# A change to a kernel

A Trainium2 kernel in raw Bass for eight cores. Each change is traced through the code before it is run; then its result is given, and at the end why.

## The inputs

From the reference program:

~~~python
kernel_name = 'mk_seq_preln_d1_jaxref_2048_bbc73f'
def setup_inputs(seed: int = 0):
    np.random.seed(seed)
    _w = jnp.asarray
    def _L0_attn_setup():
        import jax, jax.numpy as jnp
        import numpy as np
        B, T, D_IN, D_OUT = (2, 2048, 2048, 2048)
        N_HEADS, N_KV_HEADS = (32, 8)
        HEAD_DIM = D_OUT // N_HEADS
        N_REP = N_HEADS // N_KV_HEADS
        ROPE_BASE = 10000.0
        def _rope_freqs(head_dim, length, base=ROPE_BASE):
            theta = 1.0 / base ** (jnp.arange(0, head_dim, 2, dtype=jnp.float32) / head_dim)
            pos = jnp.arange(length, dtype=jnp.float32)
            freqs = jnp.outer(pos, theta)
            return (jnp.cos(freqs), jnp.sin(freqs))
        def _apply_rope(x, cos, sin):
            half = x.shape[-1] // 2
            x1, x2 = (x[..., :half], x[..., half:])
            c = cos[None, None, :, :]
            s = sin[None, None, :, :]
            return jnp.concatenate([x1 * c - x2 * s, x2 * c + x1 * s], axis=-1)
        key = jax.random.key(seed)
        ks = jax.random.split(key, 5)
        scale = 1.0 / np.sqrt(D_IN)
        return {'x': jax.random.normal(ks[0], (B, T, D_IN), dtype=jnp.float32), 'Wq': jax.random.normal(ks[1], (D_IN, D_OUT), dtype=jnp.float32) * scale, 'Wk': jax.random.normal(ks[2], (D_IN, N_KV_HEADS * HEAD_DIM), dtype=jnp.float32) * scale, 'Wv': jax.random.normal(ks[3], (D_IN, N_KV_HEADS * HEAD_DIM), dtype=jnp.float32) * scale, 'Wo': jax.random.normal(ks[4], (D_OUT, D_OUT), dtype=jnp.float32) * scale}
    _L0_attn_in = _L0_attn_setup()
    def _L0_ffn_setup():
        import jax, jax.numpy as jnp
        import numpy as np
        SEQ, BS, D, F, E = (1024, 2, 2048, 2048, 8)
        key = jax.random.key(seed)
        ks = jax.random.split(key, 8)
        s = 0.02
        return {'hidden_states': jax.random.normal(ks[0], (SEQ, BS, D), jnp.float32), 'router_w': jax.random.normal(ks[1], (D, E), jnp.float32) * s, 'gate_w': jax.random.normal(ks[2], (E, D, F), jnp.float32) * s, 'up_w': jax.random.normal(ks[3], (E, D, F), jnp.float32) * s, 'down_w': jax.random.normal(ks[4], (E, F, D), jnp.float32) * s, 'shared_gate_w': jax.random.normal(ks[5], (D, F), jnp.float32) * s, 'shared_up_w': jax.random.normal(ks[6], (D, F), jnp.float32) * s, 'shared_down_w': jax.random.normal(ks[7], (F, D), jnp.float32) * s}
    _L0_ffn_in = _L0_ffn_setup()
    _d = {
        "L0_attn_x": _L0_attn_in["x"],
        "L0_attn_Wq": _L0_attn_in["Wq"],
        "L0_attn_Wk": _L0_attn_in["Wk"],
        "L0_attn_Wv": _L0_attn_in["Wv"],
        "L0_attn_Wo": _L0_attn_in["Wo"],
        "L0_ffn_router_w": _L0_ffn_in["router_w"],
        "L0_ffn_gate_w": _L0_ffn_in["gate_w"],
        "L0_ffn_up_w": _L0_ffn_in["up_w"],
        "L0_ffn_down_w": _L0_ffn_in["down_w"],
        "L0_ffn_shared_gate_w": _L0_ffn_in["shared_gate_w"],
        "L0_ffn_shared_up_w": _L0_ffn_in["shared_up_w"],
        "L0_ffn_shared_down_w": _L0_ffn_in["shared_down_w"],
    }
    _x0 = _d["L0_attn_x"]
    _d["L0_attn_x"] = jax.random.normal(jax.random.fold_in(jax.random.key(seed), 1), (2, 4096, 2048), dtype=_x0.dtype)
    del _x0
    return _d
~~~

## The kernel

This version passes the check below. Parts that the changes do not touch are left out, as marked.

~~~python
import contextlib
import numpy as np
import ml_dtypes
import concourse.bass as bass
import concourse.mybir as mybir
from concourse.bass_utils import run_bass_kernel_spmd
F32 = mybir.dt.float32
BF16 = mybir.dt.bfloat16
AF = mybir.ActivationFunctionType
ALU = mybir.AluOpType
AX = mybir.AxisListType
BFNP = ml_dtypes.bfloat16
I32 = mybir.dt.int32
U8 = mybir.dt.uint8
D = 2048
T = 4096
NT = 1024
NDC = 16
NBLK = 8
BT = 512
NPAIR = 16
LAG = 3
NP = 6
KB = 1024
NE = 8
NSB = 15
NSL = NSB * 128
NC1 = 16
NC2 = 8
XLATE = 3
NU = 4
class Mem:
    def __init__(self, nc):
        def din(name, shape, dtype):
            return nc.dram_tensor(name, shape, dtype, kind="ExternalInput").ap()
        self.d_xbt = din("xbt", [D, T], F32)
        self.d_xot = din("xot", [D, NT], F32)
        self.d_wq = din("wq_l", [16, 128, 16, 128], F32)
        self.d_wk = din("wk_l", [128, 16, 512], F32)
        self.d_wv = din("wv_l", [128, 16, 512], F32)
        self.d_wo = din("wo_l", [4, 128, 16, 512], F32)
        self.d_rw = din("rw_l", [128, 128], F32)
        self.d_xtok = din("xtok", [NT, D], F32)
        self.d_wgu = din("wgu_l", [NE, NC1, 128, 4096], F32)
        self.d_wdn = din("wdn_l", [NE, NC2, 128, 4096], F32)
        self.d_sgu = din("sgu_l", [NC1, 128, 4096], F32)
        self.d_sdn = din("sdn_l", [NC2, 128, 4096], F32)
        self.d_id = din("identf", [128, 128], F32)
        self.d_idb = din("identb", [128, 128], BF16)
        self.d_ltri = din("ltri", [128, 128], BF16)
        self.d_tok = din("tokid", [128, 16], I32)
        self.d_rt = din("rotT", [128, 128], BF16)
        self.d_ck = din("crepk", [128, T], BF16)
        self.d_sk = din("srepk", [128, T], BF16)
        self.d_cq = din("crepq", [128, NT], BF16)
        self.d_sq = din("srepq", [128, NT], BF16)
        self.d_msk = din("cmask", [128, 64], BF16)
        self.d_cn = din("consts", [128, 40], F32)
        self.d_y = nc.dram_tensor("y", [NT, D], F32, kind="ExternalOutput").ap()
        def dram(name, shape, dtype):
            return nc.dram_tensor(name, shape, dtype, kind="Internal").ap()
        self.d_xln = dram("xln_dram", [NT, D], BF16)
        self.d_x1 = dram("x1_dram", [128, NC2 * 8 * 256], F32)
        self.d_res = dram("res_dram", [128, NC2 * 8 * 256], F32)
        self.d_slot = dram("slot_dram", [NSL, 2], I32)
        self.d_yc = [dram(f"yc_dram{c}", [NSL, 256], F32) for c in range(NC2)]
        base = (nc.sbuf_base + 31) // 32 * 32
        R0 = base
        R2 = R0 + 32 * KB
        R1 = R2 + 32 * KB
        R3 = R1 + 33 * KB
        R5 = R3 + 32 * KB
        RES = R5 + 13 * KB
        assert RES + 64 * KB <= nc.sbuf_base + nc.sbuf_bytes_remaining
        def at(name, shape, dtype, off):
            return nc.alloc_sbuf_tensor_at(name, shape, dtype, offset=off).ap()
        self.k_sb = at("k_sb", [128, 4 * T], BF16, R0)
        self.v_sb = at("v_sb", [128, 32 * 768], BF16, RES)
        self.xown = [at(f"xown{i}", [128, NDC * 512], BF16, R2 + 16 * KB * i) for i in range(2)]
        self.ctx_sb = at("ctx_sb", [128, NDC * NT], BF16, R3)
        cur = [R5]
        def r5(name, shape, dtype):
            off = (cur[0] + 31) // 32 * 32
            cur[0] = off + shape[1] * (2 if dtype == BF16 else 4)
            assert cur[0] <= R5 + 13 * KB
            return at(name, shape, dtype, off)
        self.consts = r5("consts_sb", [128, 40], F32)
        self.ident = r5("ident_sb", [128, 128], F32)
# ... lines 89 to 128 left out
        self.wo_sb = [at("wo_sb0", [128, NDC * 512], BF16, R2),
                      at("wo_sb1", [128, NDC * 512], BF16, R2 + 16 * KB),
                      at("wo_sb2", [128, NDC * 512], BF16, R0 + 16 * KB),
                      at("wo_sb3", [128, NDC * 512], BF16, RES + 48 * KB)]
        self.xt = [at(f"xt{i}", [128, D], F32, RES + 8 * KB * i) for i in range(3)]
        self.xln = [at(f"xln{i}", [128, D], BF16, W8 + 4 * KB * i) for i in range(2)]
        self.xlnT = at("xlnT", [128, NDC * NT], BF16, R1)
        SM = RES + 24 * KB
        self.bst = at("bst", [128, 24], F32, SM)
        self.mv = at("mv", [128, 2], F32, SM + 128)
        self.sd2 = at("sd2", [128, 1], F32, SM + 160)
        self.nmr = at("nmr", [128, 1], F32, SM + 192)
        self.w8 = at("w8", [128, 8], F32, SM + 224)
        self.mx8 = at("mx8", [128, 1], F32, SM + 256)
        self.cnt = at("cnt", [128, 64], F32, SM + 320)
        self.off = at("off", [128, 72], F32, SM + 640)
        self.nb = at("nb", [128, 8], F32, SM + 960)
        self.bs = at("bs", [128, 8], F32, SM + 1024)
        self.rk = at("rk", [128, 64], F32, SM + 1088)
        self.sl8 = at("sl8", [128, 8], F32, SM + 1408)
        self.ebf = at("ebf", [128, 16], F32, SM + 1472)
        self.places = at("places", [128, 64 * KB], U8, R0)
        self.ring = [self.places[:, 8 * KB * p:8 * KB * (p + 1)].bitcast(BF16) for p in range(8)]
        self.hsT = at("hsT", [128, NC1 * NT], BF16, R3)
        self.s1 = [at("s1_0", [128, 512], BF16, R1 + 32 * KB), r5("s1_1", [128, 512], BF16)]
        self.stg = [at(f"stg{i}", [128, 1024], F32, R1 + 4 * KB * i) for i in range(NU)]
        self.xsT = at("xsT", [128, NDC * NSL], BF16, RES)
        self.xrow = at("xrow", [128, D], BF16, RES + 60 * KB)
        self.hT = at("hT", [128, NC1 * NSL], BF16, R1)
        self.sl = [at(f"sl{i}", [128, 128], F32, W8 + 512 * i) for i in range(4)]
        self.h = [at(f"h{i}", [128, 128], BF16, W8 + 2 * KB + 256 * i) for i in range(4)]
        self.yst = [at(f"yst{i}", [128, 5 * 256], F32, RES + 5 * KB * i) for i in range(3)]
        self.yg = [at(f"yg{i}", [128, 8 * 256], F32, RES + 16 * KB + 8 * KB * i) for i in range(2)]
        self.rs = [at(f"rs{i}", [128, 8 * 256], F32, RES + 32 * KB + 8 * KB * i) for i in range(2)]
        with contextlib.ExitStack() as st:
            def ps(name, shape):
                return st.enter_context(nc.psum_tensor(name, shape, F32)).ap()
            self.ps_k = [ps(f"ps_k{i}", [128, 512]) for i in range(2)]
            self.ps_v = [ps(f"ps_v{i}", [128, 512]) for i in range(2)]
            self.ps_r = [ps(f"ps_r{i}", [128, 512]) for i in range(2)]
            self.ps_sum = ps("ps_sum", [128, 512])
            self.ps_ssq = ps("ps_ssq", [128, 512])
        with contextlib.ExitStack() as st:
            def ps(name, shape):
                return st.enter_context(nc.psum_tensor(name, shape, F32)).ap()
            self.ps_sc = [ps(f"ps_sc{i}", [128, 1024]) for i in range(2)]
            self.ps_ca = ps("ps_ca", [128, 512])
            self.ps_cb = ps("ps_cb", [128, 512])
            self.ps_q = [ps(f"ps_q{i}", [128, 512]) for i in range(2)]
        with contextlib.ExitStack() as st:
            def ps(name, shape, dtype=F32):
                return st.enter_context(nc.psum_tensor(name, shape, dtype)).ap()
            self.ps_w = [ps(f"ps_w{i}", [128, 512]) for i in range(4)]
            self.ps_t = [ps(f"ps_t{i}", [128, 1024], BF16) for i in range(2)]
            self.ps_l = [ps(f"ps_l{i}", [128, 512]) for i in range(2)]
class Sems:
    NAMES = (
        "cn id rt msk ck wk wv x0 x1 x2 init dch "
        "sm sq ssq xc var sd rc kp ka kr kt kd vp ve "
        "wq0 wq1 qp qa qr q34 sc ex mk av cev cs "
        "k2 zero zs wo0 wo1 wo2 wo3 xi0 xi1 xi2 wm xa st rt2 rs2 xl tt xt0 xt1 "
        "x1s0 x1s1 x1s2 xls0 xls1 lg lgr oh rkp scr slt slf eb rwl rwc sca slr xr "
        "si hh da ul0 ul1 ul2 ul3 us0 us1 us2 us3 "
        "rg0 rg1 rg2 rg3 rg4 rg5 rg6 rg7 bk es ev tt2 dmm hv ye ys0 ys1 ys2 "
        "ga0 ga1 rl0 rl1 fa yo0 yo1"
    ).split()
    def __init__(self, nc):
        self.at = {n: nc.alloc_semaphore("s_" + n) for n in self.NAMES}
    def __getitem__(self, name):
        return self.at[name]
def gp_program(e, m, S):
    for n in range(NBLK + 2):
        if n == 1:
            e.dma_start(out=m.wk_sb.rearrange("p (c m) -> p c m", c=NDC), in_=m.d_wk).then_inc(S["wk"], 16)
            e.dma_start(out=m.wv_sb.rearrange("p (c m) -> p c m", c=NDC), in_=m.d_wv).then_inc(S["wv"], 16)
        if n >= 3:
            e.wait_ge(S["vp"], 4 * (n - 2))
        src = m.d_xbt[:, n * BT:(n + 1) * BT] if n < NBLK else m.d_xot[:, (n - NBLK) * BT:(n - NBLK + 1) * BT]
        e.dma_start(out=m.xring[(n + 1) % 3].rearrange("p (c t) -> p c t", c=NDC),
                    in_=src.rearrange("(c p) t -> p c t", p=128)).then_inc(S[f"x{(n + 1) % 3}"], 16)
    e.dma_start(out=m.rw_sb, in_=m.d_rw).then_inc(S["rwl"], 16)
    e.wait_ge(S["vp"], 4 * NBLK)
    for pair in range(NPAIR):
        if pair >= 2:
            e.wait_ge(S["qp"], 2 * (pair - 1))
        e.dma_start(out=m.wqslab[pair % 2].rearrange("p (c m) -> p c m", c=NDC),
                    in_=m.d_wq[pair]).then_inc(S[f"wq{pair % 2}"], 16)
        if pair == 11:
            e.wait_ge(S["sc"], 48 * 8)
            load_wo(e, m, S, 2)
    e.wait_ge(S["qp"], 2 * NPAIR - 1)
    load_wo(e, m, S, 0)
    e.wait_ge(S["qp"], 2 * NPAIR)
    load_wo(e, m, S, 1)
    e.wait_ge(S["cs"], 2 * NPAIR)
    load_wo(e, m, S, 3)
    def shared(k):
        src = m.d_sgu[k] if k < NC1 else m.d_sdn[k - NC1]
        e.dma_start(out=m.ring[k % 8], in_=src).then_inc(S[f"rg{k % 8}"], 16)
    e.wait_ge(S["sc"], 48 * NPAIR)
    shared(0)
    shared(1)
    e.wait_ge(S["wm"], 32)
    for k in range(2, 8):
        shared(k)
    e.wait_ge(S["slt"], 1)
    e.wait_ge(S["scr"], 1)
    e.wait_ge(S["zs"], 16)
    for i in range(8):
        e.indirect_dma_start(m.d_slot, bass.IndirectOffsetOnAxis(ap=m.idx[:, i:i + 1], axis=0),
                             m.pair_sb[:, 2 * i:2 * i + 2], None).then_inc(S["sca"], 16)
    e.wait_ge(S["slr"], 16)
    e.wait_ge(S["xls0"], 64)
    e.wait_ge(S["xls1"], 64)
    for j in range(3):
        e.wait_ge(S[f"x1s{j}"], (48, 48, 32)[j])
    def rows(b):
        if b >= 1:
            e.wait_ge(S["tt"], 16 + 2 * b)
        e.indirect_dma_start(m.xrow, None, m.d_xln,
                             bass.IndirectOffsetOnAxis(ap=m.slot_sb[:, 2 * b:2 * b + 1], axis=0)
                             ).then_inc(S["xr"], 16)
    rows(0)
    for k in range(NC1):
        e.wait_ge(S["rwc"], 2 * (k + 1))
        shared(8 + k)
        if 1 <= k - XLATE + 1 < NSB:
            rows(k - XLATE + 1)
    for b in range(NC1 - XLATE + 1, NSB):
        rows(b)
    for cc in range(NC1 + NC2):
        for ex in range(NE):
            if cc == 0:
                e.wait_ge(S["dmm"], 8 * (ex + 1))
            else:
                e.wait_ge(S["bk"], NSB * (cc - 1) + ex + 8)
            src = m.d_wgu[ex, cc] if cc < NC1 else m.d_wdn[ex, cc - NC1]
            e.dma_start(out=m.ring[ex], in_=src).then_inc(S[f"rg{ex}"], 16)
        if cc > NC1:
            gather_rows(e, m, S, cc - NC1 - 1)
    gather_rows(e, m, S, NC2 - 1)
def load_wo(e, m, S, dc):
    e.dma_start(out=m.wo_sb[dc].rearrange("p (c n) -> p c n", c=NDC), in_=m.d_wo[dc]).then_inc(S[f"wo{dc}"], 16)
def gather_rows(e, m, S, c):
    for j in range(3):
        e.wait_ge(S[f"ys{j}"], 16 * (c + 1))
    if c >= 2:
        e.wait_ge(S[f"yo{c % 2}"], 16 * (c // 2))
    else:
        e.wait_ge(S["bk"], NSB * NC1)
    for i in range(8):
        e.indirect_dma_start(m.yg[c % 2][:, i * 256:(i + 1) * 256], None, m.d_yc[c],
                             bass.IndirectOffsetOnAxis(ap=m.idx[:, i:i + 1], axis=0)
                             ).then_inc(S[f"ga{c % 2}"], 16)
def sp_program(e, m, S):
    e.dma_start(out=m.consts, in_=m.d_cn).then_inc(S["cn"], 16)
    e.dma_start(out=m.ident, in_=m.d_id).then_inc(S["id"], 16)
    e.dma_start(out=m.rt_sb, in_=m.d_rt).then_inc(S["rt"], 16)
# ... lines 287 to 290 left out
    for n in range(NBLK + 2):
        if n >= 1:
            e.wait_ge(S["rc"], n)
        if n < NBLK:
            cs, sn = m.d_ck[:, n * BT:(n + 1) * BT], m.d_sk[:, n * BT:(n + 1) * BT]
        else:
            cs, sn = m.d_cq[:, (n - NBLK) * BT:(n - NBLK + 1) * BT], m.d_sq[:, (n - NBLK) * BT:(n - NBLK + 1) * BT]
        e.dma_start(out=m.ck_sb, in_=cs).then_inc(S["ck"], 16)
        e.dma_start(out=m.sk_sb, in_=sn).then_inc(S["ck"], 16)
    e.wait_ge(S["zero"], 1)
    e.dma_start(out=m.d_slot.rearrange("(b p) k -> p b k", p=128),
                in_=m.slot_sb.rearrange("p (b k) -> p b k", k=2)).then_inc(S["zs"], 16)
    e.wait_ge(S["av"], 48 * NPAIR)
    x1v = m.d_x1.rearrange("p (q i f) -> p q i f", q=NC2, i=8)
    def tile_in(i):
        e.dma_start(out=m.xt[i % 3], in_=m.d_xtok[i * 128:(i + 1) * 128, :]).then_inc(S[f"xi{i % 3}"], 16)
    for i in range(3):
        tile_in(i)
    for i in range(8):
        e.wait_ge(S["xa"], 4 * (i + 1))
        e.dma_start(out=x1v[:, :, i, :], in_=m.xt[i % 3].rearrange("p (q f) -> p q f", q=NC2)
                    ).then_inc(S[f"x1s{i % 3}"], 16)
        e.wait_ge(S["xl"], i + 1)
# ... lines 314 to 323 left out
    def half_in(u):
        e.dma_start(out=m.stg[u % NU], in_=m.d_x1[:, u * 1024:(u + 1) * 1024]).then_inc(S[f"ul{u % NU}"], 16)
# ... lines 326 to 333 left out
    for j in range(NU):
        e.wait_ge(S[f"us{j}"], 64)
    e.wait_ge(S["bk"], NSB * NC1)
    yv = m.d_y.rearrange("(i p) d -> p i d", p=128)
    def result(c):
        e.wait_ge(S["fa"], c + 1)
        e.dma_start(out=yv[:, :, c * 256:(c + 1) * 256], in_=m.yg[c % 2].rearrange("p (i f) -> p i f", i=8)
                    ).then_inc(S[f"yo{c % 2}"], 16)
    for c in range(NC2):
        if c >= 2:
            e.wait_ge(S["fa"], c - 1)
        e.dma_start(out=m.rs[c % 2], in_=m.d_res[:, c * 2048:(c + 1) * 2048]).then_inc(S[f"rl{c % 2}"], 16)
        for j in range(3):
            e.wait_ge(S["ye"], NSB * c + 5 * (j + 1))
            e.dma_start(out=m.d_yc[c].rearrange("(b p) f -> p b f", p=128)[:, 5 * j:5 * j + 5, :],
                        in_=m.yst[j].rearrange("p (b f) -> p b f", b=5)).then_inc(S[f"ys{j}"], 16)
        if c >= 1:
            result(c - 1)
    result(NC2 - 1)
    e.wait_ge(S["yo0"], 64)
    e.wait_ge(S["yo1"], 64)
def pe_program(e, m, S):
    def mm(out, lhsT, rhs, start, stop):
        return e.matmul(out, lhsT, rhs, start=start, stop=stop, skip_group_check=True)
    def sums(n):
        xb = m.xring[(n + 1) % 3]
        e.wait_ge(S[f"x{(n + 1) % 3}"], 16 * (n // 3 + 1))
        if n >= 1:
            e.wait_ge(S["xc"], n)
        for c in range(NDC):
            i = mm(m.ps_sum, m.ones_w, xb[:, c * BT:(c + 1) * BT], c == 0, c == NDC - 1)
        i.then_inc(S["sm"], 1)
    def squares(n):
        e.wait_ge(S["sq"], n + 1)
        if n >= 1:
            e.wait_ge(S["var"], n)
        for c in range(NDC):
            i = mm(m.ps_ssq, m.ones_w, m.xsq[:, c * BT:(c + 1) * BT], c == 0, c == NDC - 1)
        i.then_inc(S["ssq"], 1)
    def rotate(k):
        e.wait_ge(S["ka"], k + 1)
        if k >= 2:
            e.wait_ge(S["kt"], k - 1)
        mm(m.ps_r[k % 2], m.rt_sb, m.ka_t[k % 2], True, True).then_inc(S["kr"], 1)
    e.wait_ge(S["init"], 1)
    e.wait_ge(S["rt"], 16)
# ... lines 380 to 411 left out
    def q_part(pair, th, c):
        if c == 0:
            if th == 0:
                e.wait_ge(S[f"wq{pair % 2}"], 16 * (pair // 2 + 1))
            if pair >= 1:
                e.wait_ge(S["q34"], 2 * (pair - 1) + th + 1)
        i = mm(m.ps_q[th], m.wqslab[pair % 2][:, c * 128:(c + 1) * 128],
               m.xown[th][:, c * 512:(c + 1) * 512], c == 0, c == NDC - 1)
        if c == NDC - 1:
            i.then_inc(S["qp"], 1)
    def q_rotate(pair, th):
        e.wait_ge(S["qa"], 2 * pair + th + 1)
        mm(m.ps_q[th], m.rt_sb, m.qa, True, True).then_inc(S["qr"], 1)
    e.wait_ge(S["kd"], 4 * NBLK)
    e.wait_ge(S["ve"], 4 * NBLK)
# ... lines 427 to 432 left out
    for pair in range(NPAIR):
        kch = (3 - pair // 4) * T
        qs = m.qslot[pair % 2]
        for qb in range(2):
# ... lines 437 to 440 left out
            for g in range(nk + LAG):
                if g < nk:
                    lo = max(0, 32 * g - 512 * qb)
                    sc = m.ps_sc[n_sc % 2]
                    if n_sc >= 2:
                        e.wait_ge(S["ex"], n_sc - 1)
                    mm(sc[:, lo:512], m.k_sb[0:64, kch + g * 128: kch + (g + 1) * 128],
                       qs[0:64, qb * 512 + lo:(qb + 1) * 512], True, True)
                    mm(sc[:, 512 + lo:1024], m.k_sb[64:128, kch + g * 128: kch + (g + 1) * 128],
                       qs[64:128, qb * 512 + lo:(qb + 1) * 512], True, True).then_inc(S["sc"], 1)
                    n_sc += 1
                a = g - LAG
                if a >= 0:
                    lo = max(0, 32 * a - 512 * qb)
                    P = m.pslot[(first + a) % NP]
# ... lines 456 to 458 left out
                    else:
                        e.wait_ge(S["ex"], first + a + 1)
                    if a == 0 and blk >= 1:
                        e.wait_ge(S["cev"], blk)
                    v0 = a * 768 + (pair // 4) * 192
                    mm(m.ps_ca[:, lo:512], m.v_sb[:, v0:v0 + 128], P[:, lo:512], a == 0, a == nk - 1)
                    mm(m.ps_cb[:, lo:512], m.v_sb[:, v0 + 64:v0 + 192], P[:, 512 + lo:1024],
                       a == 0, a == nk - 1).then_inc(S["av"], 1)
                if pair + 1 < NPAIR:
                    if g < 16:
                        q_part(pair + 1, qb, g)
                    if qb == 1 and g == 4:
                        q_rotate(pair + 1, 0)
                    if qb == 1 and g == 20:
                        q_rotate(pair + 1, 1)
    def turn(k, src, group):
        if k >= 2:
            e.wait_ge(S[f"xt{k % 2}"], k // 2)
        for j in range(8):
            c = 8 * group + j
            t = e.transpose(m.ps_t[k % 2][:, j * 128:(j + 1) * 128], src[:, c * 128:(c + 1) * 128], m.identb)
        t.then_inc(S["tt"], 1)
    def turn_tile(i):
        e.wait_ge(S["xl"], i + 1)
        turn(2 * i, m.xln[i % 2], 0)
        turn(2 * i + 1, m.xln[i % 2], 1)
    def route_tile(i):
        for j in range(2):
            e.wait_ge(S[f"xt{j}"], i + 1)
        if i >= 2:
            e.wait_ge(S["lgr"], i - 1)
        for c in range(NDC):
            t = mm(m.ps_l[i % 2][:, 0:8], m.xlnT[:, c * NT + i * 128: c * NT + (i + 1) * 128],
                   m.rw_sb[:, c * 8:(c + 1) * 8], c == 0, c == NDC - 1)
        t.then_inc(S["lg"], 1)
    e.wait_ge(S["cs"], 2 * NPAIR)
    e.wait_ge(S["k2"], 48)
    for i in range(8):
        for dc in range(4):
            if i == 0:
                e.wait_ge(S[f"wo{dc}"], 16)
            else:
                e.wait_ge(S["xa"], 4 * (i - 1) + dc + 1)
            for c in range(NPAIR):
                t = mm(m.ps_w[dc], m.ctx_sb[:, c * NT + i * 128: c * NT + (i + 1) * 128],
                       m.wo_sb[dc][:, c * 512:(c + 1) * 512], c == 0, c == NPAIR - 1)
            t.then_inc(S["wm"], 1)
        if i >= 1:
            turn_tile(i - 1)
# ... lines 508 to 514 left out
    e.wait_ge(S["oh"], 8)
    mm(m.ps_l[0][:, 0:64], m.ltri, m.ohot, True, True)
    mm(m.ps_l[1][:, 0:64], m.ones_w, m.ohot, True, True).then_inc(S["rkp"], 1)
    def turn_rows(b):
        e.wait_ge(S["xr"], 16 * (b + 1))
        turn(16 + 2 * b, m.xrow, 0)
        turn(17 + 2 * b, m.xrow, 1)
    for k in range(NC1):
        e.wait_ge(S[f"rg{k % 8}"], 16 * (k // 8 + 1))
        w = m.ring[k % 8]
        for th in range(2):
            n = 2 * k + th
            if n >= 2:
                e.wait_ge(S["si"], n - 1)
            else:
                e.wait_ge(S["xa"], 32)
            for c in range(NDC):
                t = mm(m.ps_w[th], w[:, c * 256:c * 256 + 128],
                       m.xlnT[:, c * NT + th * 512: c * NT + (th + 1) * 512], c == 0, c == NDC - 1)
            if n >= 2:
                e.wait_ge(S["hh"], n - 1)
            for c in range(NDC):
                t = mm(m.ps_w[2 + th], w[:, c * 256 + 128:c * 256 + 256],
                       m.xlnT[:, c * NT + th * 512: c * NT + (th + 1) * 512], c == 0, c == NDC - 1)
            t.then_inc(S["rwc"], 1)
        if k >= XLATE:
            turn_rows(k - XLATE)
    e.wait_ge(S["hh"], 2 * NC1)
    for q in range(NC2):
        k = NC1 + q
        e.wait_ge(S[f"rg{k % 8}"], 16 * (k // 8 + 1))
        w = m.ring[k % 8]
        for i in range(8):
            n = 8 * q + i
            if n >= 4:
                e.wait_ge(S["da"], n - 3)
            for f in range(NC1):
                t = mm(m.ps_w[n % 4][:, 0:256], m.hsT[:, f * NT + i * 128: f * NT + (i + 1) * 128],
                       w[:, f * 256:(f + 1) * 256], f == 0, f == NC1 - 1)
            t.then_inc(S["dmm"], 1)
        if NC1 + q - XLATE < NSB:
            turn_rows(NC1 + q - XLATE)
    e.wait_ge(S["eb"], 1)
    place = []
    for b in range(NSB):
        r = e.alloc_register(f"place{b}")
        e.reg_load(r, m.eblk[0:1, b:b + 1])
        place.append(r)
    def block(n, b, rows):
        with e.register(f"at{n}") as r:
            e.reg_mov(r, place[b])
            v = e.snap(r, donate=True, min_val=0, max_val=7 * 16)
            start = e.lower_val(v * 512)
            for c in range(16):
                step = v * 512 + c * 512
                w = m.places[:, bass.ds(step, 512)].bitcast(BF16)
                t = mm(m.ps_w[n % 4][:, 0:256], rows[:, c * NSL + b * 128: c * NSL + (b + 1) * 128], w,
                       c == 0, c == 15)
                e.free_register(bass.RegisterHandle(name=t.ins.ins[0].regref, engine=mybir.EngineType.PE))
                if c > 0:
                    e.free_register(e.lower_val(step))
            e.free_register(start)
        t.then_inc(S["bk"], 1)
    def turn_h(n):
        c, b = n // NSB, n % NSB
        g = 4 * c + b // 4
        if b % 4 == 0:
            if g >= 2:
                e.wait_ge(S["hv"], g - 1)
        e.wait_ge(S["ev"], n + 1)
        t = e.transpose(m.ps_t[g % 2][:, (b % 4) * 128:(b % 4 + 1) * 128], m.h[n % 4], m.identb)
        t.then_inc(S["tt2"], 1)
    e.wait_ge(S["xt0"], 8 + NSB)
    e.wait_ge(S["xt1"], 8 + NSB)
    e.wait_ge(S["da"], 64)
    for cc in range(NC1 + NC2):
        if cc == NC1:
            turn_h(NSB * NC1 - 2)
            turn_h(NSB * NC1 - 1)
            e.wait_ge(S["hv"], 4 * NC1)
        for b in range(NSB):
            n = NSB * cc + b
            if b < NE:
                e.wait_ge(S[f"rg{b}"], 16 * (4 + cc))
            if cc < NC1:
                if n >= 4:
                    e.wait_ge(S["ev"], n - 3)
                block(n, b, m.xsT)
                if n >= 2:
                    turn_h(n - 2)
            else:
                k = n - NSB * NC1
                if k >= 4:
                    e.wait_ge(S["ye"], k - 3)
                block(n, b, m.hT)
def act_program(e, m, S):
    eps = m.consts[0:1, 2:3]
    def squares(n):
        e.wait_ge(S[f"x{(n + 1) % 3}"], 16 * (n // 3 + 1))
        if n >= 1:
            e.wait_ge(S["ssq"], n)
        e.activation(m.xsq, m.xring[(n + 1) % 3], AF.Square).then_inc(S["sq"], 1)
    def root(n):
        e.wait_ge(S["var"], n + 1)
        e.activation(m.rstd, m.rstd, AF.Sqrt, bias=m.consts[:, 2:3]).then_inc(S["sd"], 1)
# ... lines 620 to 639 left out
    def q_copy(pair, th):
        e.wait_ge(S["qp"], 2 * pair + th + 1)
        if 2 * pair + th >= 1:
            e.wait_ge(S["q34"], 2 * pair + th)
        e.copy(m.qa, m.ps_q[th]).then_inc(S["qa"], 1)
    for th in range(2):
        q_copy(0, th)
    n_ex = 0
    for pair in range(NPAIR):
        for qb in range(2):
            for g in range(16 * (qb + 1)):
                lo = max(0, 32 * g - 512 * qb)
                e.wait_ge(S["sc"], n_ex + 1)
                if n_ex >= NP:
                    e.wait_ge(S["av"], n_ex - NP + 1)
                e.activation(m.pslot[n_ex % NP].rearrange("p (h q) -> p h q", h=2)[:, :, lo:512],
                             m.ps_sc[n_ex % 2].rearrange("p (h q) -> p h q", h=2)[:, :, lo:512], AF.Exp,
                             bias=m.consts[:, 0:1]).then_inc(S["ex"], 1)
                n_ex += 1
                if qb == 1 and pair + 1 < NPAIR:
                    if g == 2:
                        q_copy(pair + 1, 0)
# ... lines 662 to 664 left out
    def norm_tile(i):
        e.wait_ge(S["st"], i + 1)
        e.activation(m.sd2, m.mv[:, 1:2], AF.Sqrt, bias=m.consts[:, 2:3]).then_inc(S["rt2"], 1)
        e.wait_ge(S["rs2"], i + 1)
        if i >= 2:
            e.wait_ge(S["tt"], 2 * (i - 1))
            e.wait_ge(S[f"xls{i % 2}"], 16 * (i // 2))
        e.activation(m.xln[i % 2], m.xt[i % 3], AF.Identity, bias=m.nmr, scale=m.sd2).then_inc(S["xl"], 1)
    def copy_tile(i):
        e.wait_ge(S["tt"], 2 * i + 2)
        e.copy(xT3[:, 8:16, i * 128:(i + 1) * 128], m.ps_t[1].rearrange("p (c t) -> p c t", c=8)).then_inc(S["xt1"], 1)
# ... lines 676 to 685 left out
    def copy_rows(b):
        e.wait_ge(S["tt"], 16 + 2 * b + 2)
        e.copy(xs3[:, 8:16, b * 128:(b + 1) * 128], m.ps_t[1].rearrange("p (c t) -> p c t", c=8)
               ).then_inc(S["xt1"], 1)
    for k in range(NC1):
        for th in range(2):
            n = 2 * k + th
            e.wait_ge(S["rwc"], n + 1)
            if n >= 2:
                e.wait_ge(S["hh"], n - 1)
            e.activation(m.s1[th], m.ps_w[th], AF.Silu).then_inc(S["si"], 1)
        if k >= XLATE:
            copy_rows(k - XLATE)
# ... lines 699 to 701 left out
    def copy_h(g):
        c, b0 = g // 4, 4 * (g % 4)
        w = 128 * min(4, NSB - b0)
        e.wait_ge(S["tt2"], NSB * c + b0 + w // 128)
        if g == 0:
            for j in range(NU):
                e.wait_ge(S[f"us{j}"], 64)
        e.copy(m.hT[:, c * NSL + b0 * 128: c * NSL + b0 * 128 + w], m.ps_t[g % 2][:, 0:w]).then_inc(S["hv"], 1)
    def copy_h_after(n):
        b = n % NSB
        if b % 4 == 3 or b == NSB - 1:
            copy_h(4 * (n // NSB) + b // 4)
    e.wait_ge(S["xls0"], 64)
    e.wait_ge(S["xls1"], 64)
    for n in range(NSB * NC1):
        b = n % NSB
        e.wait_ge(S["bk"], n + 1)
        if n >= 4:
            e.wait_ge(S["ev"], n - 3)
        e.activation(m.sl[n % 4], m.ps_w[n % 4][:, 0:128], AF.Silu,
                     scale=score[:, 2 * b + 1:2 * b + 2]).then_inc(S["es"], 1)
        if n >= 2:
            copy_h_after(n - 2)
    copy_h_after(NSB * NC1 - 2)
    copy_h_after(NSB * NC1 - 1)
    for n in range(NSB * NC2):
        c, b = n // NSB, n % NSB
        e.wait_ge(S["bk"], NSB * NC1 + n + 1)
        if c >= 1 and b % 5 == 0:
            e.wait_ge(S[f"ys{b // 5}"], 16 * c)
        e.copy(m.yst[b // 5][:, (b % 5) * 256:(b % 5 + 1) * 256],
               m.ps_w[(NSB * NC1 + n) % 4][:, 0:256]).then_inc(S["ye"], 1)
def dve_program(e, m, S):
    n_ch = 0
    def settle(i):
        nonlocal n_ch
        n_ch += 1
        i.then_inc(S["dch"], 1)
        e.wait_ge(S["dch"], n_ch)
# ... lines 741 to 745 left out
    def centre(n):
        xb = m.xring[(n + 1) % 3].rearrange("p (c t) -> p c t", c=NDC)
        e.wait_ge(S["sm"], n + 1)
        settle(e.tensor_scalar(m.mean, m.ps_sum, m.consts[:, 1:2], None, ALU.mult))
        e.wait_ge(S["sq"], n + 1)
        mean_bc = m.mean.rearrange("p (c t) -> p c t", c=1).to_broadcast([128, NDC, 512])
        e.tensor_tensor(xb, xb, mean_bc, ALU.subtract).then_inc(S["xc"], 1)
# ... lines 753 to 780 left out
    for n in range(NBLK):
        centre(n + 1)
        for kc in range(4):
# ... lines 784 to 788 left out
            e.wait_ge(S["kr"], k + 1)
            e.tensor_tensor(m.kt4, m.ps_r[k % 2], m.srk, ALU.mult).then_inc(S["kt"], 1)
            e.wait_ge(S["kt"], k + 1)
            e.tensor_tensor(m.k_sb[:, (3 - kc) * T + n * BT: (3 - kc) * T + (n + 1) * BT], m.kt3, m.kt4,
                            ALU.add).then_inc(S["kd"], 1)
        e.wait_ge(S["kd"], 4 * (n + 1))
        spread(n + 1)
    centre(NBLK + 1)
    spread(NBLK + 1)
    def q_rope(pair, th):
        sl = slice(th * 512, (th + 1) * 512)
        e.wait_ge(S["qr"], 2 * pair + th + 1)
        if 2 * pair + th >= 1:
            e.wait_ge(S["q34"], 2 * pair + th)
        e.tensor_tensor(m.t3h, m.qa, m.crq[:, sl], ALU.mult)
        settle(e.tensor_tensor(m.t4h, m.ps_q[th], m.srq[:, sl], ALU.mult))
        if pair >= 2:
            e.wait_ge(S["sc"], 48 * (pair - 1) - 32 * (1 - th))
        e.tensor_tensor(m.qslot[pair % 2][:, sl], m.t3h, m.t4h, ALU.add).then_inc(S["q34"], 1)
    def evict(blk):
        qb = blk % 2
        e.wait_ge(S["av"], 48 * (blk // 2) + (16, 48)[qb])
        e.tensor_copy(m.ca[qb], m.ps_ca)
        e.tensor_copy(m.cb[qb], m.ps_cb).then_inc(S["cev"], 1)
    def divide(blk):
        pair, qb = blk // 2, blk % 2
        e.wait_ge(S["cev"], blk + 1)
        if blk >= 1:
            e.wait_ge(S["cs"], blk)
        e.reciprocal(m.rc[0:64, :], m.ca[qb][64:128, :])
        settle(e.reciprocal(m.rc[64:128, :], m.cb[qb][0:64, :]))
        dst = m.ctx_sb[:, pair * NT + qb * 512: pair * NT + (qb + 1) * 512]
        e.tensor_tensor(dst[0:64, :], m.ca[qb][0:64, :], m.rc[0:64, :], ALU.mult)
        e.tensor_tensor(dst[64:128, :], m.cb[qb][64:128, :], m.rc[64:128, :], ALU.mult).then_inc(S["cs"], 1)
    e.wait_ge(S["msk"], 16)
    for th in range(2):
        q_rope(0, th)
    mk2 = m.msk_sb.rearrange("p (h q) -> p h q", h=2)
    for pair in range(NPAIR):
        for qb in range(2):
            blk = 2 * pair + qb
            if qb == 1:
# ... lines 831 to 833 left out
                divide(blk - 1)
                if pair + 1 < NPAIR:
                    q_rope(pair + 1, 0)
            elif blk >= 1:
                evict(blk - 1)
            for v in range(16):
                n = 48 * pair + (0, 32)[qb] + v
                P = m.pslot[n % NP].rearrange("p (h q) -> p h q", h=2)[:, :, 32 * v:32 * v + 32]
                e.wait_ge(S["ex"], n + 1)
                e.tensor_tensor(P, P, mk2, ALU.mult).then_inc(S["mk"], 1)
                if qb == 1 and v == 6 and pair + 1 < NPAIR:
                    q_rope(pair + 1, 1)
    evict(2 * NPAIR - 1)
    divide(2 * NPAIR - 1)
    xT3 = m.xlnT.rearrange("p (c t) -> p c t", c=NDC)
    wts = m.consts[:, 8:16]
    def copy_tile(i):
        e.wait_ge(S["tt"], 2 * i + 1)
        e.tensor_copy(xT3[:, 0:8, i * 128:(i + 1) * 128], m.ps_t[0].rearrange("p (c t) -> p c t", c=8)
                      ).then_inc(S["xt0"], 1)
    def route_tile(i):
        lg = m.ps_l[i % 2][:, 0:8]
        e.wait_ge(S["lg"], i + 1)
        settle(e.reduce_max(m.gm[:, i:i + 1], lg, axis=AX.X))
        i1 = e.scalar_tensor_tensor(m.w8, lg, m.gm[:, i:i + 1], wts, ALU.is_equal, ALU.mult)
        i1.then_inc(S["lgr"], 1)
        e.wait_ge(S["lgr"], i + 1)
        settle(e.reduce_max(m.mx8, m.w8, axis=AX.X))
        e.tensor_scalar(m.ohot[:, i * 8:(i + 1) * 8], wts, m.mx8, None, ALU.is_equal).then_inc(S["oh"], 1)
        e.wait_ge(S["oh"], i + 1)
    for i in range(8):
        xt = m.xt[i % 3]
        e.wait_ge(S[f"xi{i % 3}"], 16 * (i // 3 + 1))
        for dc in range(4):
            sl = slice(dc * 512, (dc + 1) * 512)
            e.wait_ge(S["wm"], 4 * i + dc + 1)
            e.tensor_tensor(xt[:, sl], m.ps_w[dc], xt[:, sl], ALU.add).then_inc(S["xa"], 1)
            e.wait_ge(S["xa"], 4 * i + dc + 1)
            t = e.bn_stats(m.bst[:, dc * 6:(dc + 1) * 6], xt[:, sl])
        settle(t)
        e.bn_aggr(m.mv, m.bst).then_inc(S["st"], 1)
        e.wait_ge(S["rt2"], i + 1)
        settle(e.reciprocal(m.sd2, m.sd2))
        e.scalar_tensor_tensor(m.nmr, m.mv[:, 0:1], m.consts[:, 5:6], m.sd2, ALU.mult, ALU.mult).then_inc(S["rs2"], 1)
        if i >= 1:
            copy_tile(i - 1)
# ... lines 880 to 888 left out
    e.memset(m.nb, 1.0)
    e.memset(m.bs, 0.0)
    e.memset(m.ebf, 0.0)
    settle(e.tensor_copy(m.cnt, m.ps_l[1][:, 0:64]))
    for i in range(8):
        settle(e.tensor_tensor(m.off[:, 8 * i + 8:8 * i + 16], m.off[:, 8 * i:8 * i + 8],
                               m.cnt[:, 8 * i:8 * i + 8], ALU.add))
    for k in range(1, 8):
        settle(e.scalar_tensor_tensor(m.nb, m.off[:, 64:72], m.consts[:, 16 + k:17 + k], m.nb,
                                      ALU.is_gt, ALU.add))
    for ex in range(7):
        settle(e.tensor_tensor(m.bs[:, ex + 1:ex + 2], m.bs[:, ex:ex + 1], m.nb[:, ex:ex + 1], ALU.add))
    settle(e.tensor_tensor(m.rk, m.rk, m.off[:, 0:64], ALU.add))
    rk3 = m.rk.rearrange("p (i x) -> p i x", i=8)
    settle(e.tensor_scalar(m.nb, m.bs, m.consts[:, 17:18], None, ALU.mult))
    settle(e.tensor_tensor(rk3, rk3, m.nb.rearrange("p (i x) -> p i x", i=1).to_broadcast([128, 8, 8]), ALU.add))
    settle(e.tensor_tensor(m.rk, m.rk, m.ohot, ALU.mult))
    settle(e.reduce_sum(m.sl8, rk3, axis=AX.X))
    e.tensor_copy(m.idx, m.sl8).then_inc(S["slt"], 1)
    for ex in range(NE):
        settle(e.scalar_tensor_tensor(m.ebf, m.consts[:, 24:40], m.bs[:, ex:ex + 1], m.ebf, ALU.is_ge, ALU.add))
    settle(e.tensor_scalar(m.ebf, m.ebf, 16.0, -16.0, ALU.mult, ALU.add))
    e.tensor_copy(m.eblk, m.ebf).then_inc(S["eb"], 1)
    xs3 = m.xsT.rearrange("p (c t) -> p c t", c=NDC)
    def copy_rows(b):
        e.wait_ge(S["tt"], 16 + 2 * b + 1)
        e.tensor_copy(xs3[:, 0:8, b * 128:(b + 1) * 128], m.ps_t[0].rearrange("p (c t) -> p c t", c=8)
                      ).then_inc(S["xt0"], 1)
    for k in range(NC1):
        for th in range(2):
            n = 2 * k + th
            e.wait_ge(S["si"], n + 1)
            e.tensor_tensor(m.hsT[:, k * NT + th * 512: k * NT + (th + 1) * 512], m.s1[th], m.ps_w[2 + th],
                            ALU.mult).then_inc(S["hh"], 1)
        if k >= XLATE:
            copy_rows(k - XLATE)
    for n in range(64):
        u = n // 4
        r = m.stg[u % NU][:, (n % 4) * 256:(n % 4 + 1) * 256]
        if n % 4 == 0:
            e.wait_ge(S[f"ul{u % NU}"], 16 * (u // NU + 1))
        e.wait_ge(S["dmm"], n + 1)
        e.tensor_tensor(r, m.ps_w[n % 4][:, 0:256], r, ALU.add).then_inc(S["da"], 1)
        if n % 8 == 7 and NC1 + n // 8 - XLATE < NSB:
            copy_rows(NC1 + n // 8 - XLATE)
# ... lines 934 to 936 left out
    for n in range(NSB * NC1):
        b = n % NSB
        e.wait_ge(S["es"], n + 1)
        if n >= 4:
            e.wait_ge(S["tt2"], n - 3)
        e.scalar_tensor_tensor(m.h[n % 4], m.ps_w[n % 4][:, 128:256], score[:, 2 * b + 1:2 * b + 2],
                               m.sl[n % 4], ALU.mult, ALU.mult).then_inc(S["ev"], 1)
    for c in range(NC2):
        e.wait_ge(S[f"ga{c % 2}"], 128 * (c // 2 + 1))
        e.wait_ge(S[f"rl{c % 2}"], 16 * (c // 2 + 1))
        e.tensor_tensor(m.yg[c % 2], m.yg[c % 2], m.rs[c % 2], ALU.add).then_inc(S["fa"], 1)
def build_program():
    nc = bass.Bass("TRN2", target_bir_lowering=False)
    m = Mem(nc)
    S = Sems(nc)
    with nc.Block() as blk:
        @blk.sync
        def _(e):
            sp_program(e, m, S)
        @blk.gpsimd
        def _(e):
            gp_program(e, m, S)
        @blk.tensor
        def _(e):
            pe_program(e, m, S)
        @blk.scalar
        def _(e):
            act_program(e, m, S)
        @blk.vector
        def _(e):
            dve_program(e, m, S)
    return nc
_PROG = None
def _get_prog():
    global _PROG
    if _PROG is None:
        _PROG = build_program()
    return _PROG
def _rope_tables():
    theta = (1.0 / (np.float32(10000.0) **
                    (np.arange(0, 64, 2, dtype=np.float32) / np.float32(64.0))))
    pos = np.arange(T, dtype=np.float32)
    fr = np.outer(pos, theta).astype(np.float32)
    return np.cos(fr), np.sin(fr)
def _slab4(w):
    return np.ascontiguousarray(
        w.reshape(16, 128, 16, 128).transpose(2, 1, 0, 3))
def kernel(L0_attn_x, L0_attn_Wq, L0_attn_Wk, L0_attn_Wv, L0_attn_Wo,
           L0_ffn_router_w, L0_ffn_gate_w, L0_ffn_up_w, L0_ffn_down_w,
           L0_ffn_shared_gate_w, L0_ffn_shared_up_w, L0_ffn_shared_down_w):
    x = np.asarray(L0_attn_x, dtype=np.float32)
    nc = _get_prog()
    cosf, sinf = _rope_tables()
    crepk = np.tile(cosf.T, (4, 1)).astype(BFNP)
    srepk = np.tile(sinf.T, (4, 1)).astype(BFNP)
    ident = np.eye(128, dtype=np.float32)
    R = np.zeros((128, 128), dtype=np.float32)
    for blk0 in (0, 64):
# ... lines 995 to 1003 left out
    consts = np.tile(row, (128, 1))
# ... lines 1005 to 1019 left out
    def gate_up(g, u):
        both = np.stack([np.asarray(g, np.float32).reshape(-1, 16, 128, NC1, 128),
                         np.asarray(u, np.float32).reshape(-1, 16, 128, NC1, 128)], axis=4)
        return np.ascontiguousarray(both.transpose(0, 3, 2, 1, 4, 5)).reshape(-1, NC1, 128, 4096)
    def down(w):
        return np.ascontiguousarray(np.asarray(w, np.float32).reshape(-1, 16, 128, NC2, 256)
                                    .transpose(0, 3, 2, 1, 4)).reshape(-1, NC2, 128, 4096)
# ... lines 1027 to 1031 left out
    for c in range(8):
# ... lines 1033 to 1036 left out
        crepq = np.tile(cosf[own].T, (4, 1)).astype(np.float32) / 8.0
        srepq = np.tile(sinf[own].T, (4, 1)).astype(np.float32) / 8.0
        sarr = np.arange(128)[:, None]
        qarr = np.arange(32)[None, :]
        cmask = np.tile((sarr <= 4 * qarr + jj).astype(np.float32), (1, 2))
# ... lines 1042 to 1057 left out
~~~

## The check

Each version is built for the chip and then run in the instruction-level simulator with its race detector on. The run must end, and the outputs must be finite and agree with the reference within bounds. A version can fail by a data race, a semaphore race, a deadlock, NaN or inf, wrong values, a read of memory that it has not written, or a refusal by the build. The simulator fills memory that was never written with NaN and refuses most reads of bytes that still belong to an earlier tile. The race detector takes semaphore waits and drains, with what follows from them, as order. Queue order serves between TensorE's matmuls and transposes, except in the row-tile case below; on another engine it does not order a compute instruction's write after an earlier compute instruction's read, whatever the distance. It also counts as data races, when nothing orders them, two engines on one PSUM bank and 32-partition quadrant, reads included; two matmuls from different row tiles of one tiling mode into one bank and quadrant; and two Pool instructions in which different Q7 cores both read or both write the same 16 partitions, the cores being counted from each operand's start partition. A wait on an engine's compute instruction covers its earlier compute instructions. Most reads of SBUF or PSUM bytes last written under another tensor's name are refused, padding included.

## Change 1, to the kernel above

~~~diff
--- before.py
+++ after.py
@@ -11,7 +11,6 @@
 AX = mybir.AxisListType
 BFNP = ml_dtypes.bfloat16
 I32 = mybir.dt.int32
-U8 = mybir.dt.uint8
 D = 2048
 T = 4096
 NT = 1024
@@ -29,6 +28,14 @@
 NC2 = 8
 XLATE = 3
 NU = 4
+CAST_PAIR = 5
+N_CAST = 6 + CAST_PAIR * (NPAIR - 1) + 3 + 6 + NC1
+N_CAST1 = N_CAST - NE * NC2
+CASTS = [(cc, ex) for cc in range(NC1) for ex in sorted((0, 4, 2, 6, 1, 5, 3, 7)[
+    :N_CAST1 * (cc + 1) // NC1 - N_CAST1 * cc // NC1])]
+CASTS += [(cc, ex) for cc in range(NC1, NC1 + NC2) for ex in range(NE)]
+assert len(CASTS) == N_CAST
+CAST_AT = {c: k for k, c in enumerate(CASTS)}
 class Mem:
     def __init__(self, nc):
         def din(name, shape, dtype):
@@ -62,6 +69,7 @@
         self.d_xln = dram("xln_dram", [NT, D], BF16)
         self.d_x1 = dram("x1_dram", [128, NC2 * 8 * 256], F32)
         self.d_res = dram("res_dram", [128, NC2 * 8 * 256], F32)
+        self.d_cast = [dram(f"cast_dram{k}", [128, 4096], BF16) for k in range(N_CAST)]
         self.d_slot = dram("slot_dram", [NSL, 2], I32)
         self.d_yc = [dram(f"yc_dram{c}", [NSL, 256], F32) for c in range(NC2)]
         base = (nc.sbuf_base + 31) // 32 * 32
@@ -147,8 +155,9 @@
         self.rk = at("rk", [128, 64], F32, SM + 1088)
         self.sl8 = at("sl8", [128, 8], F32, SM + 1408)
         self.ebf = at("ebf", [128, 16], F32, SM + 1472)
-        self.places = at("places", [128, 64 * KB], U8, R0)
-        self.ring = [self.places[:, 8 * KB * p:8 * KB * (p + 1)].bitcast(BF16) for p in range(8)]
+        self.places = at("places", [128, 8 * 4096], BF16, R0)
+        self.places_at = R0
+        self.ring = [self.places[:, 4096 * p:4096 * (p + 1)] for p in range(8)]
         self.hsT = at("hsT", [128, NC1 * NT], BF16, R3)
         self.s1 = [at("s1_0", [128, 512], BF16, R1 + 32 * KB), r5("s1_1", [128, 512], BF16)]
         self.stg = [at(f"stg{i}", [128, 1024], F32, R1 + 4 * KB * i) for i in range(NU)]
@@ -189,7 +198,7 @@
         "k2 zero zs wo0 wo1 wo2 wo3 xi0 xi1 xi2 wm xa st rt2 rs2 xl tt xt0 xt1 "
         "x1s0 x1s1 x1s2 xls0 xls1 lg lgr oh rkp scr slt slf eb rwl rwc sca slr xr "
         "si hh da ul0 ul1 ul2 ul3 us0 us1 us2 us3 "
-        "rg0 rg1 rg2 rg3 rg4 rg5 rg6 rg7 bk es ev tt2 dmm hv ye ys0 ys1 ys2 "
+        "rg0 rg1 rg2 rg3 rg4 rg5 rg6 rg7 cast bk es ev tt2 dmm hv ye ys0 ys1 ys2 "
         "ga0 ga1 rl0 rl1 fa yo0 yo1"
     ).split()
     def __init__(self, nc):
@@ -197,6 +206,15 @@
     def __getitem__(self, name):
         return self.at[name]
 def gp_program(e, m, S):
+    n_cast = 0
+    def cast():
+        nonlocal n_cast
+        cc, ex = CASTS[n_cast]
+        if n_cast >= 2:
+            e.wait_ge(S["cast"], 16 * (n_cast - 1))
+        src = m.d_wgu[ex, cc] if cc < NC1 else m.d_wdn[ex, cc - NC1]
+        e.dma_start(out=m.d_cast[n_cast], in_=src).then_inc(S["cast"], 16)
+        n_cast += 1
     for n in range(NBLK + 2):
         if n == 1:
             e.dma_start(out=m.wk_sb.rearrange("p (c m) -> p c m", c=NDC), in_=m.d_wk).then_inc(S["wk"], 16)
@@ -206,6 +224,8 @@
         src = m.d_xbt[:, n * BT:(n + 1) * BT] if n < NBLK else m.d_xot[:, (n - NBLK) * BT:(n - NBLK + 1) * BT]
         e.dma_start(out=m.xring[(n + 1) % 3].rearrange("p (c t) -> p c t", c=NDC),
                     in_=src.rearrange("(c p) t -> p c t", p=128)).then_inc(S[f"x{(n + 1) % 3}"], 16)
+        if 3 <= n < 9:
+            cast()
     e.dma_start(out=m.rw_sb, in_=m.d_rw).then_inc(S["rwl"], 16)
     e.wait_ge(S["vp"], 4 * NBLK)
     for pair in range(NPAIR):
@@ -216,10 +236,17 @@
         if pair == 11:
             e.wait_ge(S["sc"], 48 * 8)
             load_wo(e, m, S, 2)
+        if pair >= 1:
+            for j in range(CAST_PAIR):
+                e.wait_ge(S["sc"], 48 * (pair - 1) + 8 * j + 1)
+                cast()
     e.wait_ge(S["qp"], 2 * NPAIR - 1)
     load_wo(e, m, S, 0)
     e.wait_ge(S["qp"], 2 * NPAIR)
     load_wo(e, m, S, 1)
+    for j in range(3):
+        e.wait_ge(S["sc"], 48 * (NPAIR - 1) + 8 * j + 1)
+        cast()
     e.wait_ge(S["cs"], 2 * NPAIR)
     load_wo(e, m, S, 3)
     def shared(k):
@@ -228,6 +255,9 @@
     e.wait_ge(S["sc"], 48 * NPAIR)
     shared(0)
     shared(1)
+    for i in range(6):
+        e.wait_ge(S["wm"], 4 * (i + 1))
+        cast()
     e.wait_ge(S["wm"], 32)
     for k in range(2, 8):
         shared(k)
@@ -252,17 +282,22 @@
     for k in range(NC1):
         e.wait_ge(S["rwc"], 2 * (k + 1))
         shared(8 + k)
+        cast()
         if 1 <= k - XLATE + 1 < NSB:
             rows(k - XLATE + 1)
     for b in range(NC1 - XLATE + 1, NSB):
         rows(b)
+    e.wait_ge(S["cast"], 16 * N_CAST)
     for cc in range(NC1 + NC2):
         for ex in range(NE):
             if cc == 0:
                 e.wait_ge(S["dmm"], 8 * (ex + 1))
             else:
                 e.wait_ge(S["bk"], NSB * (cc - 1) + ex + 8)
-            src = m.d_wgu[ex, cc] if cc < NC1 else m.d_wdn[ex, cc - NC1]
+            if (cc, ex) in CAST_AT:
+                src = m.d_cast[CAST_AT[cc, ex]]
+            else:
+                src = m.d_wgu[ex, cc] if cc < NC1 else m.d_wdn[ex, cc - NC1]
             e.dma_start(out=m.ring[ex], in_=src).then_inc(S[f"rg{ex}"], 16)
         if cc > NC1:
             gather_rows(e, m, S, cc - NC1 - 1)
@@ -560,20 +595,23 @@
         r = e.alloc_register(f"place{b}")
         e.reg_load(r, m.eblk[0:1, b:b + 1])
         place.append(r)
+    at = e.alloc_register("step_at")
+    whole = e.lower_ap(m.places[:, 0:256])
     def block(n, b, rows):
-        with e.register(f"at{n}") as r:
-            e.reg_mov(r, place[b])
-            v = e.snap(r, donate=True, min_val=0, max_val=7 * 16)
-            start = e.lower_val(v * 512)
-            for c in range(16):
-                step = v * 512 + c * 512
-                w = m.places[:, bass.ds(step, 512)].bitcast(BF16)
-                t = mm(m.ps_w[n % 4][:, 0:256], rows[:, c * NSL + b * 128: c * NSL + (b + 1) * 128], w,
-                       c == 0, c == 15)
-                e.free_register(bass.RegisterHandle(name=t.ins.ins[0].regref, engine=mybir.EngineType.PE))
-                if c > 0:
-                    e.free_register(e.lower_val(step))
-            e.free_register(start)
+        e.reg_mov(at, place[b])
+        for c in range(16):
+            w = mybir.RegisterAccessPattern(ap=[[8 * 4096, 128], [1, 256]], dtype=BF16,
+                                            memsetref=whole.memsetref, regref=at.name,
+                                            is_regloc_offset=False, reg_ap_offset=at.name,
+                                            const_ap_offset=0, const_sub_tensor_id=0)
+            x = e.lower_ap(rows[:, c * NSL + b * 128: c * NSL + (b + 1) * 128])
+            out = e.lower_ap(m.ps_w[n % 4][:, 0:256])
+            t = e.add_instruction(mybir.InstMatmult(
+                name=e.bass.get_next_instruction_name(), ins=[w, x], outs=[out],
+                start_tensor_calc=c == 0, stop_tensor_calc=c == 15,
+                tile_size=(128, 128), tile_position=(0, 0), bass_skip_group_check=True))
+            if c < 15:
+                e.reg_add(at, at, 512)
         t.then_inc(S["bk"], 1)
     def turn_h(n):
         c, b = n // NSB, n % NSB
@@ -907,7 +945,7 @@
     e.tensor_copy(m.idx, m.sl8).then_inc(S["slt"], 1)
     for ex in range(NE):
         settle(e.scalar_tensor_tensor(m.ebf, m.consts[:, 24:40], m.bs[:, ex:ex + 1], m.ebf, ALU.is_ge, ALU.add))
-    settle(e.tensor_scalar(m.ebf, m.ebf, 16.0, -16.0, ALU.mult, ALU.add))
+    settle(e.tensor_scalar(m.ebf, m.ebf, 8.0 * KB, float(m.places_at - 8 * KB), ALU.mult, ALU.add))
     e.tensor_copy(m.eblk, m.ebf).then_inc(S["eb"], 1)
     xs3 = m.xsT.rearrange("p (c t) -> p c t", c=NDC)
     def copy_rows(b):
~~~

### Trace

1. The hunks in order.
   - `U8` goes. New constants `CAST_PAIR`, `N_CAST`, `CASTS`, `CAST_AT`.
   - `d_cast`: one internal DRAM tensor [128, 4096] BF16 per cast.
   - `places`: same bytes at R0, now BF16 [128, 32768]; `places_at` holds R0; `ring` slices it directly.
   - New semaphore `cast`.
   - `gp_program`: helper `cast()`, called in five places; a wait on `cast` before the expert loop; some expert loads now read `d_cast`.
   - `block`: one PE register `step_at`, a hand-built access pattern, raw `InstMatmult`, and `reg_add` by 512.
   - DVE: `ebf` scaled to byte addresses instead of multiples of 16.

2. Cast counts. N_CAST = 6 + 5·15 + 3 + 6 + 16 = 106. N_CAST1 = 106 − 64 = 42. The gate/up list takes 42(cc+1)//16 − 42cc//16 entries per cc: 2 for cc 0, 3 for cc 1, and the sum telescopes to 42. The down list adds 64, which satisfies `assert len(CASTS) == N_CAST`. Calls: `3 <= n < 9` gives 6, pairs 1 to 15 give 75, then 3, 6 and 16. That is 106, so `CASTS[n_cast]` never overruns.

3. Can the Pool stream deadlock on its new waits? At pair p it first loads `wqslab` and then waits for `sc` up to 48(p−1)+33. That score belongs to attention pair p−1, qb 1, g = 16. PE needs `wq` of pair p during attention p−1 (`q_part(pair + 1, qb, g)`), and it has been issued already. `wq` of p+1 is needed only in attention p. At p = 1 the wait reaches 33; at p = 8, 369; at p = 15, 705. None depends on a later Pool instruction. The three after the pair loop wait for 721, 729 and 737, before `load_wo(3)`, and scores do not need `wo`. The six after `shared(1)` wait for `wm` 4 to 24, all below the existing `wm` 32 wait, and all four `wo` loads precede them. In the NC1 loop a cast follows `shared(8 + k)` and waits only on earlier casts. No cycle.

4. Does a consumer see the cast data? `d_cast[k]` is written once, FP32 to BF16, by a Pool-issued DMA; the Trainium skill's DMA page allows a cast only on that path. The readers come after `e.wait_ge(S["cast"], 16 * N_CAST)` = 1696. That is the full total of all 106 DMAs, so it can only be met once each has landed. Source indexing matches: `CAST_AT[cc, ex]` returns the k whose source was `d_wgu[ex, cc]` or `d_wdn[ex, cc - NC1]`. The data reads are ordered.

5. The intermediate waits in `cast()`:
   `if n_cast >= 2: e.wait_ge(S["cast"], 16 * (n_cast - 1))`, then `e.dma_start(...).then_inc(S["cast"], 16)`.
   - n_cast = 0: no wait; 16 outstanding.
   - n_cast = 1: no wait; casts 0 and 1 are in flight together, both incrementing `cast`.
   - n_cast = 2: the wait is for 16, with up to 32 possible.

   Which increments meet 16? Cast 0's 16 are intended. Cast 1's 16 are equally good, as is a mix of both casts' engines, each posting +1 per engine. Is there an order between cast 0 and cast 1? Their neighbours on Pool at n = 3 and 4 include `e.wait_ge(S["vp"], 4 * (n - 2))` and an `x` load; those depend on x blocks and PE, not on cast 0. Nothing printed makes cast 1 wait for cast 0.

6. Could the shared queue supply that order? The Trainium skill's DMA page says that two DMAs through the same engine or queue are not ordered in completion, and that two in flight on one semaphore can satisfy an intermediate wait before the earlier has landed; it asks for one semaphore per in-flight slot. The check's own rule takes semaphore waits and drains, with what follows from them, as order, and names queue order between TensorE's matmuls and transposes.

   At a middle trip, n_cast = 50, the wait is for 784 while casts 0..49 can give 800: casts 48 and 49 are both possibly open. At the last, n_cast = 105, it is 1664 of 1680. The wait keeps this form on every trip from 2 onward.

   Is it harmless because the wait is only a throttle? No data hangs on it, so values stay right. But the check names a wait that different increments can meet as a fault by itself. The printed neighbours avoid the form: `x{(n + 1) % 3}`, `wq{pair % 2}` and `rg{k % 8}` split by slot, while `sca` and `ga` collect eight DMAs and the printed `ga` wait takes the whole group of 128. The shape here is new.

7. Address arithmetic. Before: v = 16·(count − 1), byte start v·512 = 8192(count − 1) inside `places`. Now: 8192·count + R0 − 8192 = R0 + 8192(count − 1), an address within the partition. `bs[0]` is 0, so count lies in 1..8. All values are far below 2^24, so exact in FP32 before `tensor_copy(m.eblk, m.ebf)`. The steps add 512 bytes = 256 BF16 for c = 0..14, ending at +7680, and the 256-column read ends at 8192. Each stays inside its ring place.

8. The raw matmul. `ins=[w, x]`: the removed code freed `t.ins.ins[0].regref`, the dynamic moving operand, so position 0 is the moving one. Output [128, 256] FP32 in one bank; start and stop flags as before, c == 0 and c == 15. `reg_mov` and `reg_add` sit on the same PE stream as the matmuls that use the register. Row stride 8·4096 elements matches `places`, and the bytes carry the name `places` through `memsetref`, the same tensor that `ring` writes. How the builder resolves `regref` is not shown; the printed fields are self-consistent.

9. Ring reuse: waits on `dmm` and `bk` and the `rg` counts 16·(4 + cc) are unchanged, with one DMA per expert and cc still. SBUF size is unchanged. Any use of `U8` in the left-out lines cannot be seen.

10. Weighing. Arithmetic, data ordering, ring reuse and progress hold up. The one fault is step 5's: `cast` carries two unordered DMAs while intermediate thresholds are waited on, first at n_cast = 2, early in the projection phase and on every schedule. It would not spoil values, so some chance remains that the detector accepts same-queue completions. The forecast is a reported semaphore race on `cast`.

Verdict before the run: it fails with a semaphore race (chance of passing: 30 in 100).

### Result

The version failed with a semaphore race.

~~~text
SemaphoreRace: Pool (I-400) waits for semaphore $194 s_cast >= 16, which can be met by Pool (I-394) (incremented it to 16) and also by Pool (I-397) (incremented it to 32): on hardware the wait may pass after either.
~~~

## Trying a fix

Step 5 found it: I-394 and I-397 are casts 0 and 1, and I-400 is the wait for 16 at n_cast = 2. One semaphore per slot, by n_cast % 2, is needed; the final wait must then take both totals. No other printed place shares the slip.

~~~diff
--- before.py
+++ after.py
@@ -199,5 +199,5 @@
         "x1s0 x1s1 x1s2 xls0 xls1 lg lgr oh rkp scr slt slf eb rwl rwc sca slr xr "
         "si hh da ul0 ul1 ul2 ul3 us0 us1 us2 us3 "
-        "rg0 rg1 rg2 rg3 rg4 rg5 rg6 rg7 cast bk es ev tt2 dmm hv ye ys0 ys1 ys2 "
+        "rg0 rg1 rg2 rg3 rg4 rg5 rg6 rg7 cast0 cast1 bk es ev tt2 dmm hv ye ys0 ys1 ys2 "
         "ga0 ga1 rl0 rl1 fa yo0 yo1"
     ).split()
@@ -212,7 +212,7 @@
         cc, ex = CASTS[n_cast]
         if n_cast >= 2:
-            e.wait_ge(S["cast"], 16 * (n_cast - 1))
+            e.wait_ge(S[f"cast{n_cast % 2}"], 16 * (n_cast // 2))
         src = m.d_wgu[ex, cc] if cc < NC1 else m.d_wdn[ex, cc - NC1]
-        e.dma_start(out=m.d_cast[n_cast], in_=src).then_inc(S["cast"], 16)
+        e.dma_start(out=m.d_cast[n_cast], in_=src).then_inc(S[f"cast{n_cast % 2}"], 16)
         n_cast += 1
     for n in range(NBLK + 2):
@@ -288,5 +288,6 @@
     for b in range(NC1 - XLATE + 1, NSB):
         rows(b)
-    e.wait_ge(S["cast"], 16 * N_CAST)
+    e.wait_ge(S["cast0"], 16 * ((N_CAST + 1) // 2))
+    e.wait_ge(S["cast1"], 16 * (N_CAST // 2))
     for cc in range(NC1 + NC2):
         for ex in range(NE):
~~~

Before cast k its slot has been given exactly k // 2 DMAs, and the wait asks for all of them, so no other increment can meet it. The two final waits ask for 848 each, 53 casts per slot, which covers all 106. One more semaphore stays below the 256 on the core, of which some are reserved. The remaining risk is the hand-built matmul operand with its register address, which the first fault may have hidden; its arithmetic holds by steps 7 and 8. Chance of passing: 86 in 100.

The patched version passed the check.

The pass confirms the split by slot and, with the race gone, the hand-built operand under the check's inputs; it was not run on a chip. The patch cures the fault: two casts may still be open, and every conversion stays. Given up is only the case where cast k starts before cast k − 2 has fully landed, because increments of cast k − 1 filled the count. The pair of final waits was not tested apart from the rest.

## Why change 1 failed

By the check's rules a semaphore race fails a version even where the values stay right. An increment that a wait for at least a count did not count is safe when it is ordered after the wait, or after the increments that the wait counted. The second cast's increments were neither. The Trainium skill's DMA page gives the hardware ground: two DMAs in flight on one semaphore fill each other's counts. Before the change no `cast` semaphore existed, and expert loads read the weights directly.

On a chip (not run) the early pass would loosen a throttle only: every cast has its own `d_cast` tensor, and readers wait for the full 1696. By the code, only the checker objects.

The trace in hindsight. Step 5 decided it, at the very trip the message reports, and step 6 closed the queue-order escape with the right rule, though it credits the check with a definition of the fault that only the message gives. The counts of steps 2, 3 and 6 hold when recounted: 106 casts, 784 of 800 at cast 50, 1664 of 1680 at cast 105.

The result settles the doubt whether same-queue completions would be accepted as order between casts 0 and 1 for this wait: they are not. Step 8 rested on how the builder treats the hand-built pattern, and step 7's count range on left-out constants; the patched version keeps both and passes. Step 5's remark on what `vp` depends on rested on left-out increments.

To carry over. When a throttle keeps two DMAs in flight, check that each intermediate wait counts a semaphore on which every DMA that it does not count is ordered after the wait or after the increments that it counts, even if no data depends on it. One semaphore per slot meets this.
